# A change to a kernel

A Trainium2 kernel in raw Bass. Each change is traced through the code before it is run; then its result is given, and at the end why.

## The inputs

From the reference program:

~~~python
kernel_name = 'mk_gnn_preln_d2_gnn_r8_5cfd81'
~~~

The reference program's inputs, by name, type and shape:

~~~text
x: float32 [6250, 128]
src: int32 [206250]
dst: int32 [206250]
edge_attr_128: float32 [206250, 128]
edge_weight: float32 [206250]
L0_gnn_kernel: float32 [128, 128]
L0_gnn_bias: float32 [128]
L1_gnn_W_fwd: float32 [256, 128]
L1_gnn_b_fwd: float32 [128]
L1_gnn_W_back: float32 [256, 128]
L1_gnn_b_back: float32 [128]
L1_gnn_gamma: float32 [128]
L1_gnn_beta: float32 [128]
~~~

## The kernel

This version passes the check below. Parts that the changes do not touch are left out, as marked.

~~~python
from contextlib import ExitStack
import numpy as np
import concourse.bass as bass
from concourse import mybir
F32 = mybir.dt.float32
BF16 = mybir.dt.bfloat16
I16 = mybir.dt.int16
I32 = mybir.dt.int32
ALU = mybir.AluOpType
ACT = mybir.ActivationFunctionType
AX_X = mybir.AxisListType.X
N = 6250
E = 206250
F = 128
P = 128
NP, NT = 125, 50
J = 8
GE = P * J
NG = 2 * -(-E // (2 * GE))
EP = NG * GE
FULL = E // GE
EC = EP // P
ROWFULL, ROWTAIL = divmod(E, EC)
TAILP, TAILJ = divmod(E - FULL * GE, J)
PADKEY = N
SPARE = N + 1
ROWS = 6400
REC = 4
K = 4
LN_EPS = 1e-5
AGG_EPS = 1e-7
SLOPE = 0.01
WJ = 2 * J
SLOTS = 64
STEP = 4
NEAR = 16 * -(-(E // STEP + 1) // 16)
TILES = ROWS // P
HI = -(-N // P)
SUPER = TILES // 2
PAIRS = P
HH = 2 * HI
ROUND = 12582912.0
NODE_CUTS = (slice(0, 120), slice(120, NP))
EDGE_CUTS = (slice(0, 112), slice(112, ROWFULL))
def semaphores(nc, ctx, prefix):
    taken = []
    def sem(name):
        taken.append(nc.alloc_semaphore(prefix + name))
        return taken[-1]
    def clear():
        nc.clear_and_free_semaphores(taken)
        nc.all_engine_barrier()
    ctx.callback(clear)
    return sem
class Net:
    pass
def setup_and_degrees(nc, d):
    with ExitStack() as ctx:
        sb = lambda name, shape, dt=F32: ctx.enter_context(nc.sbuf_tensor(name, shape, dt))
        sem = semaphores(nc, ctx, "setup_")
        CUT = 10
# ... lines 62 to 67 left out
        rec = sb("rec", [P, NG, REC, J])
# ... lines 69 to 106 left out
        step = sem("step")
        stored = sem("stored")
        cleared = sem("cleared")
        AT, THEN = 20, 36
        SECTIONS = ((1, AT, "offsets"), (AT, THEN, "deviations"), (THEN, NG // 4, None))
        block = ctx.enter_context(nc.Block())
        @block.sync
        def _(sp):
# ... lines 115 to 139 left out
            sp.dma_start(groups(d.dst_offset), rel16[:]).then_inc(stored, 16)
            sp.dma_start(d.rec.rearrange("g p r -> p g r"), rec[:].rearrange("p g r j -> p g (r j)")).then_inc(stored, 16)
            sp.wait_ge(g_ready, 1)
            for cut in NODE_CUTS:
# ... lines 144 to 147 left out
        def _(pool):
            nc.gpsimd.memset(d.ident[:], 0.0).then_inc(ident_ready, 1)
            nc.gpsimd.memset(d.ones[:], 1.0).then_inc(iota_ready, 1)
            nc.gpsimd.iota(iota_i[:], pattern=[[1, P]], base=0, channel_multiplier=0).then_inc(iota_ready, 1)
            nc.gpsimd.iota(d.part_i[:], pattern=[[0, J]], base=0, channel_multiplier=1).then_inc(iota_ready, 1)
            pool.wait_ge(ident_ready, 1)
            nc.gpsimd.affine_select(out=d.ident[:], in_=d.ident[:], compare_op=ALU.not_equal, fill=1.0, base=0,
# ... lines 155 to 161 left out
        def _(act):
            act.wait_ge(x_in, 32)
            for t in range(NT):
                if t >= 2:
                    act.wait_ge(sums_ready, t - 1)
                nc.scalar.activation(scratch[:, t % 2, :], x[:, t, :], ACT.Copy, accum_out=stat[:, 0, t:t + 1]).then_inc(sums_ready, 1)
            act.wait_ge(mean_ready, 1)
            for t in range(NT):
                act.wait_ge(sums_ready, NT + t - 1)
                nc.scalar.activation(scratch[:, t % 2, :], x[:, t, :], ACT.Square, bias=stat[:, 0, t:t + 1], accum_out=stat[:, 1, t:t + 1]).then_inc(sums_ready, 1)
            act.wait_ge(var_ready, 1)
            nc.scalar.activation(stat[:, 2, :], stat[:, 1, :], ACT.Sqrt).then_inc(std_ready, 1)
# ... lines 174 to 179 left out
        def _(dve):
            count = [0]
            def link(ins):
                count[0] += 1
                ins.then_inc(done, 1)
                dve.wait_ge(done, count[0])
# ... lines 186 to 213 left out
            nc.vector.tensor_copy(w_parts[:, 2, :, :], twice(row_f[:]))
            nc.vector.tensor_copy(numbers[:], d.iota[:]).then_inc(parts_ready, 1)
            dve.wait_ge(parts_ready, 1)
            def offsets():
                dve.wait_ge(base_ready, 1)
                link(nc.vector.tensor_copy(base_b[:], spread[:, 0:NG]))
                nc.vector.tensor_copy(d.base_i[:], base_b[0:1, :])
                nc.vector.tensor_tensor(rel_f, dst_f, base_b[:].unsqueeze(2).to_broadcast([P, NG, J]), ALU.subtract).then_inc(rec_ready, 1)
                dve.wait_ge(rec_ready, 1)
                nc.vector.tensor_copy(rel16[:], rel_f).then_inc(rec_ready, 1)
# ... lines 224 to 228 left out
                dve.wait_ge(sums_ready, NT)
                nc.vector.tensor_scalar(stat[:, 0, :], stat[:, 0, :], -1.0 / F, None, ALU.mult).then_inc(mean_ready, 1)
            def deviations():
                dve.wait_ge(wide_summed, 1)
                nc.vector.tensor_scalar(d.windowed[:], spread[0:1, 256:257], 0.5, None, ALU.is_lt)
                dve.wait_ge(sums_ready, 2 * NT)
                nc.vector.tensor_scalar(stat[:, 1, :], stat[:, 1, :], 1.0 / F, LN_EPS, ALU.mult, ALU.add).then_inc(var_ready, 1)
                dve.wait_ge(std_ready, 1)
                link(nc.vector.reciprocal(stat[:, 1, :], stat[:, 2, :]))
                nc.vector.tensor_tensor(stat[:, 0, :], stat[:, 0, :], stat[:, 1, :], ALU.mult).then_inc(scale_ready, 1)
            def one_hots(i, h):
                n = 2 * i + h
                pair = lambda t, width: t[:, bass.ds(WJ * n, WJ), :].unsqueeze(2).to_broadcast([P, WJ, width // 2, 2])
                counted = lambda width: numbers[:, 0:width].rearrange("p (c two) -> p c two", two=2).unsqueeze(1).to_broadcast([P, WJ, width // 2, 2])
                for m, cols in enumerate((col_w[:, h, :, 3, :], col_hot[:, h, :, :])):
                    nc.vector.tensor_tensor(in_twos(cols), counted(NT), pair(col_of[:, m, :, :], NT), ALU.is_equal).then_inc(step, 1)
                    nc.vector.tensor_tensor(in_twos(row_hot[:, h, m, :, :]), counted(P), pair(row_of[:, m, :, :], P), ALU.is_equal)
                dve.wait_ge(step, 2 * n + 1)
                for part in range(3):
                    last = nc.vector.tensor_tensor(in_twos(col_w[:, h, :, part, :]), in_twos(col_w[:, h, :, 3, :]), pair(w_parts[:, part, :, :], NT), ALU.mult)
                last.then_inc(hot_ready, 1)
            one_hots(0, 0)
# ... lines 251 to 266 left out
            for part in range(3):
                link(nc.vector.tensor_tensor(deg[:], deg[:], hist[0:NP, part * NT:(part + 1) * NT], ALU.add))
            link(nc.vector.tensor_scalar(has_edge[:], deg[:], 0.0, None, ALU.is_gt))
            nc.vector.tensor_scalar(deg[:], deg[:], 1e-30, None, ALU.max).then_inc(var_ready, 1)
            dve.wait_ge(std_ready, 2)
            link(nc.vector.reciprocal(stat[:, 0, :], stat[:, 2, :]))
            link(nc.vector.tensor_tensor(d.dinv[:], stat[:, 0, :], has_edge[:], ALU.mult))
            dve.wait_ge(normed, NT)
            nc.vector.tensor_tensor(x[:], x[:], d.dinv[:].unsqueeze(2).to_broadcast([NP, NT, F]), ALU.mult).then_inc(g_ready, 1)
        @block.tensor
        def _(pe):
            def offsets():
                pe.wait_ge(rec_in, 16 * 3)
                pe.wait_ge(iota_ready, 3)
                nc.tensor.matmul(spread[:, 0:NG], d.ones[0:1, :], dst_f[0:1, :, 0], start=True, stop=True).then_inc(base_ready, 1)
                pe.wait_ge(wide_ready, 1)
                nc.tensor.matmul(spread[0:1, 256:257], wide[:, 2:3], d.ones[:, 0:1], start=True, stop=True).then_inc(wide_summed, 1)
            def chunks(i, h, first, last):
                pe.wait_ge(hot_ready, 2 * i + h + 1)
                for j in range(WJ):
                    ends = dict(start=first and j == 0, stop=last and j == WJ - 1)
                    nc.tensor.matmul(hist[:, 0:4 * NT], row_hot[:, h, 0, j, :], col_w[:, h, j, :, :].rearrange("p s n -> p (s n)"), **ends)
                    done_with = nc.tensor.matmul(hist_dst[:, 0:NT], row_hot[:, h, 1, j, :], col_hot[:, h, j, :], **ends)
                done_with.then_inc(hist_ready if last else hot_used, 1)
            chunks(0, 0, True, False)
            chunks(0, 1, False, False)
            for begin, end, then in SECTIONS:
                with pe.Fori(begin, end) as i:
                    chunks(i, 0, False, False)
                    chunks(i, 1, False, False)
                if then == "offsets":
                    offsets()
            chunks(NG // 4, 0, False, True)
def edge_pass(nc, d, name, rows_from, row_at, key_row, tables, weighted=False, attr=False, window_sums=False):
    width = tables[0].shape[1]
    windowed = row_at is None
    key_lin = (d.src_key, d.dst_key)[key_row]
    with ExitStack() as ctx:
        sb = lambda nm, shape, dt=F32: ctx.enter_context(nc.sbuf_tensor(f"{name}_{nm}", shape, dt))
        sem = semaphores(nc, ctx, name + "_")
        rec = sb("rec", [P, 2, REC, J])
        key_b = sb("key_b", [P, 2, P, J], I16)
        same = sb("same", [P, 2, J, P])
        earlier = sb("earlier", [P, J, P])
        before = sb("before", [P, J])
        to_f = sb("to_f", [P, J])
        to_i = sb("to_i", [P, 2, J], I32)
        pay = sb("pay", [P, 2, J, F])
        sums = sb("sums", [P, 2, J, width])
        if not windowed:
            at_i = sb("at_i", [P, 2, J], I32)
            rows = sb("rows", [P, 2, J, F])
        if attr:
            attrs = sb("attrs", [P, 2, J, F])
        if windowed:
            rel_b = sb("rel_b", [P, 2, P, J], BF16)
            window = sb("window", [P, 2, F])
            spread_hot = sb("spread_hot", [P, 2, J, P])
            sum_hot = sb("sum_hot", [P, 2, J, P])
        B = 4
        bank, row_bank, win_bank = d.bank[0:B], d.bank[4:6], d.bank[6:8]
        rec_in = [sem(f"rec_in{h}") for h in range(2)]
        key_in = [sem(f"key_in{h}") for h in range(2)]
        at_in = [sem(f"at_in{h}") for h in range(2)]
        attr_in = [sem(f"attr_in{h}") for h in range(2)]
        tail_in = sem("tail_in")
        rel_in = [sem(f"rel_in{h}") for h in range(2)]
        window_in = [sem(f"window_in{h}") for h in range(2)]
        rows_in = [[sem(f"rows_in{h}_{j}") for j in range(J)] for h in range(2)] if not windowed else None
        spread_ready, same_ready, sum_ready = sem("spread_ready"), sem("same_ready"), sem("sum_ready")
        step, to_ready = sem("step"), sem("to_ready")
        row_ready = sem("row_ready")
        paid = sem("paid")
        summed = sem("summed")
        group_done = sem("group_done")
        window_added = sem("window_added")
        staged = sem("staged")
        turns, load_turns = sem("turns"), sem("load_turns")
        added = [sem(f"added{k}") for k in range(K)]
        per_table = J // K
        LAST = NG // 2 - 1
        block = ctx.enter_context(nc.Block())
        def loop(eng, half):
            half(0, 0, True)
            half(0, 1, True)
            with eng.Fori(1, LAST) as i:
                half(i, 0, False)
                half(i, 1, False)
            half(LAST, 0, False)
            half(LAST, 1, False)
        def group_at(g):
            return slice(g * GE, (g + 1) * GE) if isinstance(g, int) else bass.ds(g * GE, GE)
        @block.sync
        def _(sp):
            def half(i, h, first):
                g = 2 * i + h
                if not first:
                    sp.wait_ge(to_ready, g - 1)
                    sp.sem_inc(load_turns, 1)
                    sp.wait_ge(paid, J * (g - 1))
                    sp.sem_inc(load_turns, 1)
                everywhere = lambda a: a[group_at(g)].rearrange("(o e) -> o e", o=1).to_broadcast([P, GE])
                flat = lambda t: t[:, h, :, :].rearrange("p q j -> p (q j)")
                sp.dma_start(rec[:, h, :, :].rearrange("p r j -> p (r j)"),
                             d.rec[bass.ds(g, 1), :, :].rearrange("o p r -> (o p) r")).then_inc(rec_in[h], 16)
                if windowed:
                    sp.dma_start(flat(rel_b), everywhere(d.dst_offset)).then_inc(rel_in[h], 16)
                sp.dma_start(flat(key_b), everywhere(key_lin)).then_inc(key_in[h], 16)
                if not first:
                    sp.wait_ge(group_done, g - 1)
                    sp.sem_inc(load_turns, 1)
                if windowed:
                    base = sp.value_load(d.base_i[0:1, bass.ds(g, 1)], min_val=0, max_val=N)
                    sp.dma_start(window[:, h, :], rows_from[bass.ds(base, P), :]).then_inc(window_in[h], 16)
                if not windowed:
                    sp.dma_start(at_i[:, h, :], row_at[group_at(g)].rearrange("(p j) -> p j", j=J)).then_inc(at_in[h], 16)
                if attr and not (isinstance(g, int) and g == FULL):
                    sp.dma_start(flat(attrs), d.edge_attr[group_at(g), :].rearrange("(p j) f -> p (j f)", j=J)).then_inc(attr_in[h], 16)
                if attr and isinstance(g, int) and g == FULL:
                    at = g * GE + TAILP * J
                    sp.dma_start(flat(attrs[0:TAILP]), d.edge_attr[g * GE:at, :].rearrange("(p j) f -> p (j f)", j=J)).then_inc(attr_in[h], 16)
                    sp.dma_start(attrs[TAILP:TAILP + 1, h, 0:TAILJ, :].rearrange("p j f -> p (j f)"),
                                 d.edge_attr[at:E, :].rearrange("(p j) f -> p (j f)", p=1)).then_inc(tail_in, 16)
            loop(sp, half)
        @block.gpsimd
        def _(pool):
            def gather(i, h, j, first):
# ... lines 394 to 399 left out
                        pool.wait_ge(group_done, g - 1)
                        pool.wait_ge(paid, J * (g - 1))
                    pool.sem_inc(turns, 1)
                nc.gpsimd.indirect_dma_start(
                    out=rows[:, h, j, :], out_offset=None, in_=rows_from,
                    in_offset=bass.IndirectOffsetOnAxis(ap=at_i[:, h, j:j + 1], axis=0)).then_inc(rows_in[h][j], 16)
            def scatter(i, h, j, first):
                g = 2 * i + h
                if j == 0:
                    pool.wait_ge(to_ready, g + 1)
                pool.wait_ge(staged, J * g + j + 1)
                if not (first and h == 0 and j < K):
                    pool.wait_ge(added[j % K], 16 * (per_table * g + j // K))
                pool.sem_inc(turns, 1)
                nc.gpsimd.indirect_dma_start(
                    out=tables[j % K], out_offset=bass.IndirectOffsetOnAxis(ap=to_i[:, h, j:j + 1], axis=0),
                    in_=sums[:, h, j, :], in_offset=None, compute_op=ALU.add).then_inc(added[j % K], 16)
            for j in range(J):
                gather(0, 0, j, True)
            for j in range(J):
                gather(0, 1, j, True)
                scatter(0, 0, j, True)
            with pool.Fori(1, NG // 2) as i:
                for j in range(J):
                    gather(i, 0, j, False)
                    scatter(i - 1, 1, j, False)
                for j in range(J):
                    gather(i, 1, j, False)
                    scatter(i, 0, j, False)
            for j in range(J):
                scatter(LAST, 1, j, False)
            for k in range(K):
                pool.wait_ge(added[k], 16 * per_table * NG)
        @block.vector
        def _(dve):
            def add_window(g, h):
                dve.wait_ge(group_done, g + 1)
                base = dve.value_load(d.base_i[0:1, bass.ds(g, 1)], min_val=0, max_val=N)
                if not isinstance(g, int) or g > 0:
                    dve.wait_ge(window_added, g)
                at = bass.ds(base, P)
                nc.vector.tensor_tensor(d.attr_sums[:, at], d.attr_sums[:, at], win_bank[h][:, 0:P], ALU.add).then_inc(window_added, 1)
            def half(i, h, first):
                g = 2 * i + h
                dve.wait_ge(rec_in[h], 16 * (i + 1))
                if not first:
                    dve.wait_ge(group_done, g - 1)
                per_edge = lambda r: rec[:, h, r, :].unsqueeze(2).to_broadcast([P, J, P])
                by_chunk = lambda t: t[:, h, :, :].rearrange("p q j -> p j q")
                if windowed:
                    dve.wait_ge(rel_in[h], 16 * (i + 1))
                    nc.vector.tensor_scalar(spread_hot[:, h, :, :], by_chunk(rel_b), d.part[:, 0:1], None, ALU.is_equal).then_inc(spread_ready, 1)
                dve.wait_ge(key_in[h], 16 * (i + 1))
                nc.vector.tensor_tensor(same[:, h, :, :], by_chunk(key_b), per_edge(key_row), ALU.is_equal).then_inc(same_ready, 1)
                if windowed:
                    nc.vector.tensor_tensor(sum_hot[:, h, :, :], d.iota[:].unsqueeze(1).to_broadcast([P, J, P]), per_edge(2),
                                            ALU.is_equal).then_inc(sum_ready, 1)
                dve.wait_ge(same_ready, g + 1)
                nc.vector.tensor_tensor(earlier[:], same[:, h, :, :], d.before_me[:].unsqueeze(1).to_broadcast([P, J, P]), ALU.mult).then_inc(step, 1)
                nc.vector.tensor_tensor(to_f[:], d.spare[:], rec[:, h, key_row, :], ALU.subtract)
                dve.wait_ge(step, 5 * g + 1)
                nc.vector.reduce_sum(before[:], earlier[:], AX_X).then_inc(step, 1)
                dve.wait_ge(step, 5 * g + 2)
                nc.vector.tensor_scalar(before[:], before[:], 0.0, None, ALU.is_gt).then_inc(step, 1)
                dve.wait_ge(step, 5 * g + 3)
                nc.vector.tensor_tensor(to_f[:], to_f[:], before[:], ALU.mult).then_inc(step, 1)
                dve.wait_ge(step, 5 * g + 4)
                nc.vector.tensor_tensor(to_f[:], to_f[:], rec[:, h, key_row, :], ALU.add).then_inc(step, 1)
                dve.wait_ge(step, 5 * g + 5)
                if not first:
                    for k in range(K):
                        dve.wait_ge(added[k], 16 * per_table * (g - 1))
                nc.vector.tensor_copy(to_i[:, h, :], to_f[:]).then_inc(to_ready, 1)
                dve.wait_ge(to_ready, g + 1)
                if windowed and not (first and h == 0):
                    add_window(g - 1, 1 - h)
            loop(dve, half)
            if windowed:
                add_window(NG - 1, 1)
        @block.tensor
        def _(pe):
            def half(i, h, first):
                g = 2 * i + h
                def spread(j):
                    if not windowed or j >= J:
                        return
                    if not (first and h == 0 and j < 2):
                        pe.wait_ge(paid, J * g + j - 1)
                    nc.tensor.matmul(row_bank[j % 2][:, 0:F], spread_hot[:, h, j, :], window[:, h, :], start=True, stop=True).then_inc(row_ready, 1)
                if windowed:
                    pe.wait_ge(spread_ready, g + 1)
                    pe.wait_ge(window_in[h], 16 * (i + 1))
                spread(0)
                spread(1)
                pe.wait_ge(same_ready, g + 1)
                if windowed:
                    pe.wait_ge(sum_ready, g + 1)
                    if not first:
                        pe.wait_ge(window_added, g - 1)
                if attr:
                    pe.wait_ge(attr_in[h], 16 * (i + 1))
                    if isinstance(i, int) and g == FULL:
                        pe.wait_ge(tail_in, 16)
                for j in range(J):
                    ends = dict(start=(j == 0), stop=(j == J - 1))
                    if window_sums:
                        nc.tensor.matmul(win_bank[h][:, 0:P], attrs[:, h, j, :], sum_hot[:, h, j, :], **ends)
                    pe.wait_ge(paid, J * g + j + 1)
                    if not (first and h == 0 and j < B):
                        pe.wait_ge(staged, J * g + j + 1 - B)
                    last = nc.tensor.matmul(bank[j % B][:, 0:F], same[:, h, j, :], pay[:, h, j, :], start=True, stop=True)
                    if attr:
                        last = nc.tensor.matmul(bank[j % B][:, F:2 * F], same[:, h, j, :], attrs[:, h, j, :], start=True, stop=True)
                    last.then_inc(summed, 1)
                    spread(j + 2)
                pe.wait_ge(summed, J * (g + 1))
                pe.sem_inc(group_done, 1)
            loop(pe, half)
        @block.scalar
        def _(act):
            def half(i, h, first):
                g = 2 * i + h
                def make_pay(j):
                    if j >= J:
                        return
                    if j == 0:
                        act.wait_ge(rec_in[h], 16 * (i + 1))
                        if not first:
                            act.wait_ge(group_done, g - 1)
                    if windowed:
                        act.wait_ge(row_ready, J * g + j + 1)
                        row = row_bank[j % 2][:, 0:F]
                    else:
                        act.wait_ge(rows_in[h][j], 16 * (i + 1))
                        row = rows[:, h, j, :]
                    if weighted:
                        nc.scalar.activation(pay[:, h, j, :], row, ACT.Copy, scale=rec[:, h, 3, j:j + 1]).then_inc(paid, 1)
                    else:
                        nc.scalar.copy(pay[:, h, j, :], row).then_inc(paid, 1)
                make_pay(0)
                for j in range(J):
                    make_pay(j + 1)
                    act.wait_ge(summed, J * g + j + 1)
                    if not first:
                        act.wait_ge(added[j % K], 16 * (per_table * (g - 2) + j // K + 1))
                    nc.scalar.copy(sums[:, h, j, :], bank[j % B][:, 0:width]).then_inc(staged, 1)
            loop(act, half)
def gcn_nodes(nc, d):
    with ExitStack() as ctx:
        sb = lambda name, shape, dt=F32: ctx.enter_context(nc.sbuf_tensor("n1_" + name, shape, dt))
        sem = semaphores(nc, ctx, "n1_")
        HT = NT // 2
        PB = 3
# ... lines 553 to 561 left out
        EC = E // NP
# ... lines 563 to 598 left out
        def _(sp):
            def load_part(n):
                r, k = divmod(n, K)
                if n >= PB:
                    sp.wait_ge(part_used, n - PB + 1)
                for cut in NODE_CUTS:
                    sp.dma_start(part[cut, n % PB, :, :], half(nodes(d.tab_gcn[k]), r)[cut, :, 0:F]).then_inc(part_in[n % PB], 16)
# ... lines 606 to 620 left out
            sp.dma_start(w[:], d.kernel).then_inc(w_in, 16)
            sp.dma_start(bias[:], d.bias.rearrange("(o f) -> o f", o=1).to_broadcast([NP, F])).then_inc(w_in, 16)
            for cut in NODE_CUTS:
                sp.dma_start(x[cut], nodes(d.x)[cut]).then_inc(x_in, 16)
# ... lines 625 to 638 left out
        def _(pool):
            pool.wait_ge(row_ready, 1)
            pool.sem_inc(turns, 1)
            for t in range(TILES):
                nc.gpsimd.indirect_dma_start(
                    out=near[:, t, :], out_offset=None, in_=d.near,
                    in_offset=bass.IndirectOffsetOnAxis(ap=near_row_i[:, t:t + 1], axis=0)).then_inc(near_in, 16)
        @block.vector
        def _(dve):
            count = [0]
            def link(ins):
                count[0] += 1
                ins.then_inc(done, 1)
                dve.wait_ge(done, count[0])
            def starts():
# ... lines 654 to 661 left out
                link(nc.vector.reduce_sum(tile_cnt[:], cnt_tp[:], AX_X))
                nc.vector.tensor_copy(tile_cnt_b[:], tile_cnt[:].to_broadcast([TILES, P])).then_inc(cnt_ready, 1)
                dve.wait_ge(cnt_turned, 1)
                nc.vector.tensor_copy(cnt_pt[:], cnt_turn).then_inc(cnt_copied, 1)
# ... lines 666 to 695 left out
            def add_up(r):
                dve.wait_ge(acc_in[r], 32)
                for n in range(r * K, (r + 1) * K):
                    dve.wait_ge(part_in[n % PB], 32 * (n // PB + 1))
                    nc.vector.tensor_tensor(half(acc, r), half(acc, r), part[:, n % PB, :, :], ALU.add).then_inc(part_used, 1)
                    dve.wait_ge(part_used, n + 1)
            def products(r):
                for t in range(r * HT, (r + 1) * HT):
                    dve.wait_ge(prod_ready, t + 1)
                    nc.vector.scalar_tensor_tensor(scaled[:, t % 2, :], prod[t % 2][0:NP, 0:F], d.dinv[:, t:t + 1], bias[:],
                                                   ALU.mult, ALU.add).then_inc(prod_used, 1)
                    dve.wait_ge(prod_used, t + 1)
                    nc.vector.scalar_tensor_tensor(x[:, t, :], scaled[:, t % 2, :], 0.0, x[:, t, :], ALU.max, ALU.add,
                                                   accum_out=stat[:, 0, t:t + 1]).then_inc(x1_ready, 1)
                dve.wait_ge(x1_ready, HT * (r + 1))
                here = slice(r * HT, (r + 1) * HT)
                nc.vector.tensor_scalar(stat[:, 0, here], stat[:, 0, here], -1.0 / F, None, ALU.mult).then_inc(mean_ready, 1)
            starts()
            add_up(0)
# ... lines 715 to 720 left out
            dve.wait_ge(squared, NT)
            nc.vector.tensor_scalar(stat[:, 1, :], stat[:, 1, :], 1.0 / F, LN_EPS, ALU.mult, ALU.add).then_inc(var_ready, 1)
            dve.wait_ge(std_ready, 1)
            link(nc.vector.reciprocal(stat[:, 1, :], stat[:, 2, :]))
            dve.wait_ge(mean_ready, 2)
            nc.vector.tensor_tensor(stat[:, 0, :], stat[:, 0, :], stat[:, 1, :], ALU.mult).then_inc(scale_ready, 1)
        @block.tensor
        def _(pe):
# ... lines 729 to 735 left out
            def turn(t):
                if t >= 2:
                    pe.wait_ge(accT_ready, t - 1)
                nc.tensor.transpose(turned_at(t), acc[:, t, :], d.ident[0:NP, 0:NP]).then_inc(turn_ready, 1)
            def tiles(r):
                pe.wait_ge(part_used, K * (r + 1))
                turn(r * HT)
                for t in range(r * HT, (r + 1) * HT):
                    if t + 1 < (r + 1) * HT:
                        turn(t + 1)
                    if t >= 2:
                        pe.wait_ge(prod_used, t - 1)
                    pe.wait_ge(accT_ready, t + 1)
                    nc.tensor.matmul(prod[t % 2][0:NP, 0:F], accT[:, t % 2, :], w[:], start=True, stop=True).then_inc(prod_ready, 1)
# ... lines 750 to 762 left out
        def _(act):
            def turns_of(r):
                for t in range(r * HT, (r + 1) * HT):
                    act.wait_ge(turn_ready, t + 1)
                    if t >= 2:
                        act.wait_ge(prod_ready, t - 1)
                    nc.scalar.copy(accT[:, t % 2, :], turned_at(t)).then_inc(accT_ready, 1)
            def square(r):
                act.wait_ge(mean_ready, r + 1)
                for t in range(r * HT, (r + 1) * HT):
                    if t >= 2:
                        act.wait_ge(squared, t - 1)
                    nc.scalar.activation(squares[:, t % 2, :], x[:, t, :], ACT.Square, bias=stat[:, 0, t:t + 1],
                                         accum_out=stat[:, 1, t:t + 1]).then_inc(squared, 1)
            turns_of(0)
            for n, (t0, t1) in enumerate(batches):
# ... lines 779 to 789 left out
def dense_sums(nc, d):
    with ExitStack() as ctx:
        sb = lambda nm, shape, dt=F32: ctx.enter_context(nc.sbuf_tensor("ds_" + nm, shape, dt))
        sem = semaphores(nc, ctx, "ds_")
        QN = WJ
        GOES = PAIRS // QN
        PB = 4
        BATCHES = PAIRS // PB
        PER_GO = QN // PB
        HB = 4
        BLOCKS = -(-HI // HB)
        CHUNK = 10
        CHUNKS = TILES // CHUNK
        POOL_CHUNKS = 2
# ... lines 804 to 815 left out
        B = len(pair_bank)
# ... lines 817 to 830 left out
        FIRST_GO = {1: 2, 2: 3, 4: 4, 5: 5, 6: 6, 8: 7}
        AHEAD_GO = {10: 0, 11: 1}
        wide = lambda b: min(HB, HI - b * HB)
        def cut_chunk(eng, ops, c, link):
            tiles = slice(c * CHUNK, (c + 1) * CHUNK)
            h1 = src_sums[:, c * CHUNK * F:(c + 1) * CHUNK * F].rearrange("p (t f) -> p t f", f=F)
            eng.wait_ge(h1_in[c], 16)
            link(ops.tensor_copy(parts[:, tiles, 0, :], h1))
            link(ops.tensor_tensor(h1, h1, parts[:, tiles, 0, :], ALU.subtract))
            link(ops.tensor_copy(parts[:, tiles, 1, :], h1))
            ops.tensor_tensor(parts[:, tiles, 2, :], h1, parts[:, tiles, 1, :], ALU.subtract).then_inc(parts_ready[c], 1)
            eng.wait_ge(parts_ready[c], 1)
            ops.memset(src_sums[:, c * CHUNK * F:(c + 1) * CHUNK * F], 0.0).then_inc(src_zeroed, 1)
        def loop(eng, pair_of_tiles, head=1, peeled=0):
            for i in range(head):
                pair_of_tiles(i, 0, i == 0, False)
                pair_of_tiles(i, 1, i == 0, False)
            last = SUPER // 2 - peeled
            with eng.Fori(head, last) as i:
                pair_of_tiles(i, 0, False, False)
                pair_of_tiles(i, 1, False, False)
            for i in range(last, SUPER // 2):
                pair_of_tiles(i, 0, False, False)
                pair_of_tiles(i, 1, False, False)
            pair_of_tiles(SUPER // 2, 0, False, True)
# ... lines 856 to 884 left out
            def link(ins):
                count[0] += 1
                ins.then_inc(cut, 1)
                pool.wait_ge(cut, count[0])
# ... lines 889 to 908 left out
        def _(dve):
            count = [0]
            def link(ins):
                count[0] += 1
                ins.then_inc(done, 1)
                dve.wait_ge(done, count[0])
            def one_hots(t, odd, go, first=False):
# ... lines 916 to 925 left out
                nc.vector.tensor_tensor(in_twos(lo_hot[:, go % 2, :, :]), counted(P), per_place(0, P), ALU.is_equal)
                nc.vector.tensor_tensor(in_twos(hi_hot[:, go % 2, :, :]), counted(HH), per_place(1, HH), ALU.is_equal).then_inc(hot_ready, 1)
            nc.vector.tensor_copy(ident_b[:], d.ident[:]).then_inc(ready, 1)
            link(nc.vector.tensor_copy(numbers[:], d.iota[:]))
# ... lines 930 to 953 left out
            def pairs(t, h, batch, first=False):
                go, at = divmod(batch, PER_GO)
                if at == 0:
                    pe.wait_ge(hot_ready, GOES * t + go + 1)
                if not (first and batch < B):
                    back = B if batch >= B else batch + BATCHES - max(n for n in range(BATCHES) if n % B == batch)
                    pe.wait_ge(pair_copied, BATCHES * t + batch - back + 1)
                for c in range(PB):
                    q = at * PB + c
                    last = nc.tensor.matmul(pair_bank[batch % B][:, c * HH:(c + 1) * HH], lo_hot[:, go % 2, q, :], hi_hot[:, go % 2, q, :],
                                            start=True, stop=True)
                last.then_inc(pair_ready, 1)
# ... lines 966 to 971 left out
                def turn(b):
                    if b >= BLOCKS:
                        return
                    u, v = BLOCKS * t + b, (BLOCKS * h + b) % 2
                    if not (first and h == 0 and b < 2):
                        pe.wait_ge(turn_copied, u - 1)
                    for half in range(2):
                        for k in range(wide(b)):
                            at = (half * HB + k) * P
                            ins = nc.tensor.transpose(turn_bank[v][:, at:at + P], counts[:, h, b * HB + k, half, :], ident_b[:])
                    ins.then_inc(turn_ready, 1)
# ... lines 983 to 1015 left out
            def keep_counts(t, h, batch, first=False):
                if batch == 0 and not first:
                    act.wait_ge(back_ready, BLOCKS * (t - 1))
                act.wait_ge(pair_ready, BATCHES * t + batch + 1)
                to = counts[:, h, :, :, :].rearrange("p t b q -> p (t b) q")[:, :, batch * PB:(batch + 1) * PB]
                nc.scalar.copy(to, pair_bank[batch % B][:, 0:PB * HH].rearrange("p (c k) -> p k c", c=PB)).then_inc(pair_copied, 1)
# ... lines 1022 to 1025 left out
                def keep_turned(b):
                    if b >= BLOCKS:
                        return
                    u, v = BLOCKS * t + b, (BLOCKS * h + b) % 2
                    act.wait_ge(turn_ready, u + 1)
                    if not (first and h == 0 and b < 2):
                        act.wait_ge(back_ready, u - 1)
                    n = wide(b) * P
                    nc.scalar.copy(turned[:, v, :, 0:n], turn_bank[v].rearrange("p (b q) -> p b q", b=2)[:, :, 0:n]).then_inc(turn_copied, 1)
# ... lines 1035 to 1045 left out
def clear_tables(nc, tables):
    with ExitStack() as ctx:
        sem = semaphores(nc, ctx, "clear_")
        zeroed, cleared = sem("zeroed"), sem("cleared")
        CUT = 5
        zeros = ctx.enter_context(nc.sbuf_tensor("clear_zeros", [P, ROWS // P // CUT * 2 * F], F32))
        block = ctx.enter_context(nc.Block())
        @block.gpsimd
        def _(pool):
            nc.gpsimd.memset(zeros[:], 0.0).then_inc(zeroed, 1)
        @block.sync
        def _(sp):
            sp.wait_ge(zeroed, 1)
            for t in tables:
                view = t.rearrange("(p q r) c -> p q (r c)", p=P, q=CUT)
                for q in range(CUT):
                    sp.dma_start(view[:, q, :], zeros[:, 0:view.shape[2]]).then_inc(cleared, 16)
            sp.wait_ge(cleared, 16 * CUT * len(tables))
def turn_tables(nc, d, name, tables, outs):
    with ExitStack() as ctx:
        sb = lambda nm, shape, dt=F32: ctx.enter_context(nc.sbuf_tensor(f"{name}_{nm}", shape, dt))
        sem = semaphores(nc, ctx, name + "_")
        M = len(outs)
# ... lines 1069 to 1077 left out
            def block_of_rows(b):
                at = bass.ds(b * P, P)
                for k in range(K):
                    sp.dma_start(part[:, k, :], tables[k][at, 0:M * F]).then_inc(loaded, 16)
                sp.wait_ge(folded, M * (b + 1))
                sp.sem_inc(store_turns, 1)
                for m, out in enumerate(outs):
                    sp.dma_start(out[:, at], stage[:, m, :]).then_inc(stored, 16)
# ... lines 1086 to 1090 left out
        def _(dve):
            with dve.Fori(0, ROWS // P) as b:
                dve.wait_ge(loaded, 16 * K * (b + 1))
                nc.vector.reduce_sum(total[:], part[:].rearrange("p k f -> p f k"), AX_X).then_inc(added, 1)
        @block.tensor
        def _(pe):
            with pe.Fori(0, ROWS // P) as b:
                pe.wait_ge(added, b + 1)
                for m in range(M):
                    last = nc.tensor.transpose(turn[m][:, 0:P], total[:, m * F:(m + 1) * F], d.ident[:])
                last.then_inc(turned, 1)
        @block.scalar
        def _(act):
            def keep(b, first):
                act.wait_ge(turned, b + 1)
                if not first:
                    act.wait_ge(stored, 16 * M * b)
                for m in range(M):
                    nc.scalar.copy(stage[:, m, :], turn[m][:, 0:P]).then_inc(folded, 1)
            keep(0, True)
            with act.Fori(1, ROWS // P) as b:
                keep(b, False)
def load_sums(nc, d):
    with ExitStack() as ctx:
        sem = semaphores(nc, ctx, "load_")
# ... lines 1116 to 1119 left out
        def _(sp):
            sp.dma_start(d.src_sums[:, 0:N], d.src_t[:, 0:N]).then_inc(loaded, 16)
            for h in range(2):
                sp.dma_start(d.src_attr_half(h), d.table_half(0, h)).then_inc(acc_in, 16)
            for k in range(1, K):
                for h in range(2):
                    if k >= 2:
                        sp.wait_ge(part_used, 2 * (k - 2) + h + 1)
                    sp.dma_start(d.part_half(h), d.table_half(k, h)).then_inc(part_in[h], 16)
            sp.wait_ge(part_used, 2 * (K - 1))
            sp.dma_start(d.attr_by_dst[:, 0:N], d.attr_t[:, 0:N]).then_inc(loaded, 16)
            sp.wait_ge(loaded, 32)
        @block.vector
        def _(dve):
            dve.wait_ge(acc_in, 32)
            for k in range(1, K):
                for h in range(2):
                    dve.wait_ge(part_in[h], 16 * k)
                    if k >= 2:
                        dve.wait_ge(part_used, 2 * (k - 2) + h + 1)
                    nc.vector.tensor_tensor(d.src_attr_half(h), d.src_attr_half(h), d.part_half(h), ALU.add).then_inc(part_used, 1)
def last_nodes(nc, d):
    with ExitStack() as ctx:
        sb = lambda name, shape, dt=F32: ctx.enter_context(nc.sbuf_tensor("n2_" + name, shape, dt))
        sem = semaphores(nc, ctx, "n2_")
# ... lines 1145 to 1157 left out
        B = len(prod)
        HT = NT // 2
        SKEW = HT + 4
# ... lines 1161 to 1171 left out
        def _(sp):
            for m, a in enumerate((d.w_back[F:2 * F, :], d.w_back[0:F, :], d.w_fwd[F:2 * F, :], d.w_fwd[0:F, :])):
                sp.dma_start(w[:, m, :], a).then_inc(w_in, 16)
            for m, a in enumerate((d.b_back, d.b_fwd, d.gamma, d.beta)):
                sp.dma_start(per_feature[:, m, :], a.rearrange("(o f) -> o f", o=1).to_broadcast([NP, F])).then_inc(w_in, 16)
            sp.dma_start(row_sums[:], d.row_t[:, 0:N]).then_inc(row_in, 16)
            for cut in NODE_CUTS:
# ... lines 1179 to 1187 left out
        def _(pool):
            pool.wait_ge(w_in, 16 * 8)
            pool.wait_ge(x1_in, 32)
            nc.gpsimd.tensor_tensor(x1[:], x1[:], per_feature[:, 3, :].unsqueeze(1).to_broadcast([NP, NT, F]), ALU.add).then_inc(beta_added, 1)
        @block.vector
        def _(dve):
            count = [0]
            def link(ins):
                count[0] += 1
                ins.then_inc(done, 1)
                dve.wait_ge(done, count[0])
# ... lines 1199 to 1201 left out
            def add_biases(t):
                dve.wait_ge(prod_ready, t + 1)
                nc.vector.scalar_tensor_tensor(biased[:, t % 2, :], per_feature[:, 0, :], d.cnt_src[:, t:t + 1], prod[t % B][0:NP, 0:F],
                                               ALU.mult, ALU.add).then_inc(prod_used, 1)
            for r in range(2):
                for t in range(r * HT, (r + 1) * HT):
                    add_biases(t)
                    dve.wait_ge(prod_used, t + 1)
                    nc.vector.scalar_tensor_tensor(agg[:, t, :], per_feature[:, 1, :], d.cnt_dst[:, t:t + 1], biased[:, t % 2, :],
                                                   ALU.mult, ALU.add).then_inc(agg_ready, 1)
                    dve.wait_ge(agg_ready, t + 1)
                    nc.vector.scalar_tensor_tensor(leaky[:, t % 2, :], agg[:, t, :], SLOPE, agg[:, t, :], ALU.mult, ALU.max).then_inc(leaky_ready, 1)
                    dve.wait_ge(leaky_ready, t + 1)
                    if t == 0:
                        dve.wait_ge(h1_in, 32)
                    nc.vector.scalar_tensor_tensor(agg[:, t, :], leaky[:, t % 2, :], per_count[:, t:t + 1], h1[:, t, :], ALU.mult, ALU.add,
                                                   accum_out=stat[:, 0, t:t + 1]).then_inc(sum_ready, 1)
                dve.wait_ge(sum_ready, HT * (r + 1))
                here = slice(r * HT, (r + 1) * HT)
                nc.vector.tensor_scalar(stat[:, 0, here], stat[:, 0, here], -1.0 / F, None, ALU.mult).then_inc(mean_ready, 1)
            dve.wait_ge(squared, NT)
            nc.vector.tensor_scalar(stat[:, 1, :], stat[:, 1, :], 1.0 / F, LN_EPS, ALU.mult, ALU.add).then_inc(var_ready, 1)
            dve.wait_ge(std_ready, 1)
            link(nc.vector.reciprocal(stat[:, 1, :], stat[:, 2, :]))
            dve.wait_ge(mean_ready, 2)
            nc.vector.tensor_tensor(stat[:, 0, :], stat[:, 0, :], stat[:, 1, :], ALU.mult).then_inc(scale_ready, 1)
            dve.wait_ge(beta_added, 1)
            dve.wait_ge(scale_ready, 1)
# ... lines 1230 to 1232 left out
            for n, r in enumerate((1, 0)):
                if r == 0:
                    dve.wait_ge(normed, HT)
                nc.vector.tensor_tensor(half(agg, r), half(agg, r), per_feature[:, 2, :].unsqueeze(1).to_broadcast([NP, HT, F]), ALU.mult).then_inc(scaled, 1)
                dve.wait_ge(scaled, n + 1)
                nc.vector.tensor_tensor(half(agg, r), half(agg, r), half(x1, r), ALU.add).then_inc(out_ready, 1)
        @block.tensor
        def _(pe):
            def turn(t):
                if t >= NT:
                    return
                if t >= 2:
                    pe.wait_ge(turn_copied, t - 1)
                nc.tensor.transpose(turned[t % 2][:, 0:NP], d.src_attr[:, t, :], d.ident[0:NP, 0:NP]).then_inc(turn_ready, 1)
# ... lines 1247 to 1261 left out
        def _(act):
            def square(t):
                act.wait_ge(mean_ready, t // HT + 1)
                if t >= 2:
                    act.wait_ge(squared, t - 1)
                nc.scalar.activation(squares[:, t % 2, :], agg[:, t, :], ACT.Square, bias=stat[:, 0, t:t + 1],
                                     accum_out=stat[:, 1, t:t + 1]).then_inc(squared, 1)
            for t in range(NT):
                act.wait_ge(turn_ready, t + 1)
# ... lines 1271 to 1282 left out
def program(nc, d):
    dram = lambda name, shape, dt=F32: nc.dram_tensor(name, shape, dt).ap()
# ... lines 1285 to 1288 left out
    d.rec = dram("edge_records", (NG, P, REC * J))
# ... lines 1290 to 1296 left out
    with ExitStack() as ctx:
        sb = lambda name, shape, dt=F32: ctx.enter_context(nc.sbuf_tensor(name, shape, dt))
# ... lines 1299 to 1303 left out
        d.iota = sb("iota", [P, P])
        d.part_i = sb("part_i", [P, J], I32)
        d.part = sb("part", [P, J])
        d.before_me = sb("before_me", [P, P])
# ... lines 1308 to 1313 left out
        d.bank = [ctx.enter_context(nc.psum_tensor(f"bank{b}", [P, 512], F32)) for b in range(8)]
        with nc.sbuf_tensor("attr_sums", [F, ROWS], F32) as d.attr_sums:
# ... lines 1316 to 1322 left out
        with ExitStack() as inner:
            wide = lambda name, shape: inner.enter_context(nc.sbuf_tensor(name, shape, F32))
# ... lines 1325 to 1327 left out
            HT = NT // 2
# ... lines 1329 to 1342 left out
INPUTS = {"x": "x", "src": "src", "dst": "dst", "edge_attr_128": "edge_attr", "edge_weight": "w", "L0_gnn_kernel": "kernel",
          "L0_gnn_bias": "bias", "L1_gnn_W_fwd": "w_fwd", "L1_gnn_b_fwd": "b_fwd", "L1_gnn_W_back": "w_back",
          "L1_gnn_b_back": "b_back", "L1_gnn_gamma": "gamma", "L1_gnn_beta": "beta"}
def kernel(**inputs):
# ... lines 1347 to 1351 left out
    for name, short in INPUTS.items():
        a = np.ascontiguousarray(inputs[name])
        arrays[f"in_{name}"] = a
        d.__dict__[short] = nc.dram_tensor(f"in_{name}", a.shape, mybir.dt.from_np(a.dtype), kind="ExternalInput").ap()
    d.out = nc.dram_tensor("out", (N, F), F32, kind="ExternalOutput").ap()
# ... lines 1357 to 1359 left out
~~~

## The check

Each version is built for the chip and then run in the instruction-level simulator with its race detector on. The run must end, and the outputs must be finite and agree with the reference within bounds. A version can fail by a data race, a semaphore race, a deadlock, NaN or inf, wrong values, a read of memory that it has not written, or a refusal by the build. The simulator fills memory that was never written with NaN and refuses most reads of bytes that still belong to an earlier tile.

## Change 1, to the kernel above

~~~diff
--- before.py
+++ after.py
@@ -325,6 +325,7 @@
             sum_hot = sb("sum_hot", [P, 2, J, P])
         B = 4
         bank, row_bank, win_bank = d.bank[0:B], d.bank[4:6], d.bank[6:8]
+        iota_ps, before_me_ps = win_bank[0][:, P:2 * P], win_bank[1][:, P:2 * P]
         rec_in = [sem(f"rec_in{h}") for h in range(2)]
         key_in = [sem(f"key_in{h}") for h in range(2)]
         at_in = [sem(f"at_in{h}") for h in range(2)]
@@ -334,7 +335,7 @@
         window_in = [sem(f"window_in{h}") for h in range(2)]
         rows_in = [[sem(f"rows_in{h}_{j}") for j in range(J)] for h in range(2)] if not windowed else None
         spread_ready, same_ready, sum_ready = sem("spread_ready"), sem("same_ready"), sem("sum_ready")
-        step, to_ready = sem("step"), sem("to_ready")
+        step, to_ready, consts = sem("step"), sem("to_ready"), sem("consts")
         row_ready = sem("row_ready")
         paid = sem("paid")
         summed = sem("summed")
@@ -439,6 +440,9 @@
                     dve.wait_ge(window_added, g)
                 at = bass.ds(base, P)
                 nc.vector.tensor_tensor(d.attr_sums[:, at], d.attr_sums[:, at], win_bank[h][:, 0:P], ALU.add).then_inc(window_added, 1)
+            nc.vector.tensor_copy(iota_ps, d.iota[:]).then_inc(consts, 1)
+            nc.vector.tensor_copy(before_me_ps, d.before_me[:]).then_inc(consts, 1)
+            dve.wait_ge(consts, 2)
             def half(i, h, first):
                 g = 2 * i + h
                 dve.wait_ge(rec_in[h], 16 * (i + 1))
@@ -450,22 +454,22 @@
                     dve.wait_ge(rel_in[h], 16 * (i + 1))
                     nc.vector.tensor_scalar(spread_hot[:, h, :, :], by_chunk(rel_b), d.part[:, 0:1], None, ALU.is_equal).then_inc(spread_ready, 1)
                 dve.wait_ge(key_in[h], 16 * (i + 1))
-                nc.vector.tensor_tensor(same[:, h, :, :], by_chunk(key_b), per_edge(key_row), ALU.is_equal).then_inc(same_ready, 1)
+                for j in range(J):
+                    last = nc.vector.tensor_scalar(same[:, h, j, :], key_b[:, h, :, j], rec[:, h, key_row, j:j + 1], None, ALU.is_equal)
+                last.then_inc(same_ready, 1)
                 if windowed:
-                    nc.vector.tensor_tensor(sum_hot[:, h, :, :], d.iota[:].unsqueeze(1).to_broadcast([P, J, P]), per_edge(2),
+                    nc.vector.tensor_tensor(sum_hot[:, h, :, :], iota_ps.unsqueeze(1).to_broadcast([P, J, P]), per_edge(2),
                                             ALU.is_equal).then_inc(sum_ready, 1)
-                dve.wait_ge(same_ready, g + 1)
-                nc.vector.tensor_tensor(earlier[:], same[:, h, :, :], d.before_me[:].unsqueeze(1).to_broadcast([P, J, P]), ALU.mult).then_inc(step, 1)
                 nc.vector.tensor_tensor(to_f[:], d.spare[:], rec[:, h, key_row, :], ALU.subtract)
-                dve.wait_ge(step, 5 * g + 1)
-                nc.vector.reduce_sum(before[:], earlier[:], AX_X).then_inc(step, 1)
-                dve.wait_ge(step, 5 * g + 2)
-                nc.vector.tensor_scalar(before[:], before[:], 0.0, None, ALU.is_gt).then_inc(step, 1)
-                dve.wait_ge(step, 5 * g + 3)
-                nc.vector.tensor_tensor(to_f[:], to_f[:], before[:], ALU.mult).then_inc(step, 1)
-                dve.wait_ge(step, 5 * g + 4)
+                for j in range(J):
+                    last = nc.vector.scalar_tensor_tensor(earlier[:, j, :], key_b[:, h, :, j], rec[:, h, key_row, j:j + 1], before_me_ps,
+                                                          ALU.is_equal, ALU.mult, accum_out=before[:, j:j + 1])
+                last.then_inc(step, 1)
+                dve.wait_ge(step, 3 * g + 1)
+                nc.vector.scalar_tensor_tensor(to_f[:], before[:], 0.0, to_f[:], ALU.is_gt, ALU.mult).then_inc(step, 1)
+                dve.wait_ge(step, 3 * g + 2)
                 nc.vector.tensor_tensor(to_f[:], to_f[:], rec[:, h, key_row, :], ALU.add).then_inc(step, 1)
-                dve.wait_ge(step, 5 * g + 5)
+                dve.wait_ge(step, 3 * g + 3)
                 if not first:
                     for k in range(K):
                         dve.wait_ge(added[k], 16 * per_table * (g - 1))
~~~

### Trace

1. The diff hunk by hunk.
- Hunk 1 adds `iota_ps` and `before_me_ps`: columns 128:256 of `win_bank[0]` (bank 6) and `win_bank[1]` (bank 7).
- Hunk 2 adds the semaphore `consts`.
- Hunk 3 adds two VectorE copies, SBUF to PSUM, and `dve.wait_ge(consts, 2)` before the group loop.
- Hunk 4 makes `same` with eight `tensor_scalar` calls. It moves the `sum_hot` input to `iota_ps` and makes `earlier` and `before` with eight `scalar_tensor_tensor` calls that read `before_me_ps`. One fused step replaces the threshold and the multiply. `step` goes from five to three per group, and a wait on `same_ready` goes.

2. Space and shape of the PSUM views. A bank is [128, 512] fp32, 2 KiB per partition. Columns 128:256 are bytes 512 to 1023. The window sums use `win_bank[h][:, 0:P]`, bytes 0 to 511, so no byte is shared. The copies write fp32, four bytes, which the Trainium skill's PSUM page allows from VectorE. No SBUF is added.

3. Are the constants written before they are read? `tensor_copy(iota_ps, d.iota[:])` and `tensor_copy(before_me_ps, d.before_me[:])` each add 1 to `consts`, and the same queue waits for 2 before any half. Both sources are SBUF tensors of `program` that the old code read in the same places; the lines filling them are partly left out. PE cannot write bank 6 or 7 earlier in this block, since its window matmuls follow `pe.wait_ge(same_ready, g + 1)`, which VectorE raises after the copies. Closed.

4. Can the window matmuls erase the constants? The first has `start=(j == 0)`. On the PSUM page, that clears the written bits over the whole bank but not the data, and VectorE reads see the data. Columns 128:256 keep their values. Closed.

5. Operands of `same`: `key_b[:, h, :, j]` is [128, 128] int16 with a step of 8 elements; the scalar is `rec[:, h, key_row, j:j + 1]`, [128, 1] fp32; the output row is 128 wide. Keys up to 6250 are exact in fp32. `last.then_inc(same_ready, 1)` keeps one increment per group, on the eighth call of one in-order queue, so PE's `wait_ge(same_ready, g + 1)` keeps its count.

6. `key_b` is now read by the later `earlier` calls too. Does the reload still wait for them? SP loads group g into `key_b[:, h]` after `sp.wait_ge(to_ready, g - 1)`. At g = 2 that is 1, raised by group 0's `tensor_copy(to_i...)`, which follows the waits on `step` 1, 2 and 3. `step` 1 is raised by the last `key_b` reader. For a middle g = 100 the value is 99, so group 98 is complete; for g = 201 it is 200. Closed.

7. The `step` count: group 0 waits 1, 2, 3; group 1 waits 4, 5, 6; group 201 waits 604, 605, 606. Three increments per group match `3 * g + 1` to `3 * g + 3`. The subtract into `to_f` precedes the eight accumulating calls, and the fused call waits on the last of those. The next group's subtract follows the wait that covers the `to_i` copy. The removed `dve.wait_ge(same_ready, g + 1)` guarded VectorE's own read of `same`, which is gone. Closed.

8. Values of `before`: each call forms equality times `before_me_ps` and gives an accumulator output. Printed calls in `products` take a row sum through `accum_out` with ops `max, add`. That a call ending in `mult` also sums is not settled by those lines; the Trainium skill does not say which reduction `scalar_tensor_tensor` uses. If it sums, `before[:, j]` equals the old `reduce_sum`, and the fused `is_gt, mult` equals the two removed calls. This stays a small doubt. Each call has one PSUM tensor input, so the one-PSUM-input limit is kept.

9. Who else touches bank 6 while VectorE reads `iota_ps`? With window sums on, PE runs `nc.tensor.matmul(win_bank[h][:, 0:P], attrs[:, h, j, :], sum_hot[:, h, j, :], **ends)`, eight per group, into bank 6 for even g and bank 7 for odd g, all 128 partitions. VectorE's half g waits only `group_done` at `g - 1`, so groups up to g - 2 are finished on PE and group g - 1 may be running.
- Group 0: VectorE raises `sum_ready` to 1, then reads bank 7 in `earlier`. PE may start on bank 6. Different banks.
- Group 1: `first` is true, so there is no `group_done` wait before `sum_hot`. VectorE needs `rec_in[1]`, `rel_in[1]` and `key_in[1]`, then reads `iota_ps` in bank 6. PE's group 0 writes bank 6 through j = 0 to 7, paced by `paid`. Nothing orders that read against those matmuls.

10. Middle trip, g = 2: VectorE waits `group_done` 1, so group 0 is done, while PE may be in group 1, writing bank 7. The eight `scalar_tensor_tensor` calls read `before_me_ps` in bank 7 then. `add_window(1, 1)` waits `group_done` 2, but stands after those reads in the half. At g = 3 `sum_hot` reads bank 6 while PE may write it for group 2. The last, g = 201, reads bank 6 against group 200. The overlap recurs on every trip.

11. Does any semaphore close it from the PE side? `pe.wait_ge(window_added, g - 1)` at group g - 1 would ask only `g - 2`: that orders PE after the old window addition, not after VectorE's reads for group g. `same_ready` and `sum_ready` for group g - 1 also precede those reads. No wait closes either direction. In the old code, win banks were touched by VectorE only in `add_window`, after `group_done` of that very group, and PE's reuse waited on `window_added`.

12. Is disjoint width enough? The PSUM page states that two engines on one bank and quadrant at once raise `PSUM_COLLISION`, even at disjoint columns, with reads mostly returning wrong data. Here all four quadrants are shared. The check counts a bank conflict as a data race. A non-windowed pass has no window matmul in these banks, so it is unaffected. The calls that choose `window_sums` are in left-out lines of `program`, but `add_window` in a windowed pass reads exactly these banks, and only this matmul writes columns 0:128.

13. Weighing: PE's window matmuls of group g - 1 against VectorE's reads of the constants in the same bank for group g are unordered from g = 1 onward and probably overlap in time, since VectorE works one group ahead. The accumulator reduction is a lesser doubt, met only in the values. The forecast is a PSUM bank conflict in the windowed pass; a pass would need a detector that looks at bytes alone.

Verdict before the run: it fails with a data race (chance of passing: 22 in 100).

### Result

The version failed with a data race.

~~~text
PsumBankConflict: PSUM bank conflict (core 0): DVE READ(bank6) and the earlier PE WRITE(bank6) both use PSUM bank 6, partitions 0-31, and nothing orders them: the earlier instruction is PE instruction #3249 and engine DVE is only synchronized with PE instructions through #3234.
Prior Instruction I-2014 :  PE Matmult out=[dt.float32@bank6_set:[[512, 128], [1, 128]]] in=[dt.float32@gw_sum_hot_set+384:[[2048, 128], [1, 128]], dt.float32@gw_attrs_set+384:[[2048, 128], [1, 128]]] start_tensor_calc=False stop_tensor_calc=False tile_size=(128, 128) tile_position=(0, 0) 
Current Instruction I-1692 : DVE TensorTensor out=[dt.float32@gw_sum_hot_set+1024:[[2048, 128], [1, 1024]]] in=[dt.float32@bank6_set+128:[[512, 128], [0, 8], [1, 128]], dt.float32@gw_rec_set+48:[[64, 128], [1, 8], [0, 128]]] op=AluOpType.is_equal  update:S[gw_sum_ready]++1
~~~

## Trying a fix

Step 9 found it: DVE's `sum_hot` read of bank6 at h = 1 (`+1024`) is unordered with PE's h = 0, j = 3 window matmul (`+384`). Step 10 names bank 7 likewise. Both constants need banks PE never writes; `B = 2` frees banks 2 and 3 without serialising VectorE.

~~~diff
--- before.py
+++ after.py
@@ -324,7 +324,7 @@
             spread_hot = sb("spread_hot", [P, 2, J, P])
             sum_hot = sb("sum_hot", [P, 2, J, P])
-        B = 4
+        B = 2
         bank, row_bank, win_bank = d.bank[0:B], d.bank[4:6], d.bank[6:8]
-        iota_ps, before_me_ps = win_bank[0][:, P:2 * P], win_bank[1][:, P:2 * P]
+        iota_ps, before_me_ps = d.bank[2][:, 0:P], d.bank[3][:, 0:P]
         rec_in = [sem(f"rec_in{h}") for h in range(2)]
         key_in = [sem(f"key_in{h}") for h in range(2)]
~~~

Only VectorE touches banks 2 and 3 in `edge_pass` now. `J` is a multiple of 2, so `bank[j % B]` and the `staged` wait still match across groups. ScalarE issues `make_pay(j)` after staging item j - 2, so the stricter wait adds no cycle. No space is added. The main remaining risk is step 8: `accum_out` under `mult` may not sum, which the race would have hidden and which would give wrong values. Chance of passing: 77 in 100.

The patched version passed the check.

The run confirms that the patched version passes; it was not run on a chip. The patch cures the fault: VectorE alone uses banks 2 and 3 in this pass, and the constants stay in PSUM. Banks that PE never writes are one cure and not a need: waits that order VectorE's reads and PE's window matmuls would satisfy the rule too. It gives up two of the four `bank` buffers. The tighter `staged` wait adds hardly any order, since ScalarE already stages item j - 2 before it issues `make_pay(j)`. The forecast's doubt over `accum_out` brought no failure.

## Why change 1 failed

The rule that decides the case, stated on the PSUM page, goes by bank and 32-partition quadrant, not by bytes. The kernel before the change kept to it by reading `d.iota` and `d.before_me` in SBUF; VectorE touched these banks only in `add_window`, after `group_done` of that group.

A chip would be harmed where the accesses overlap in time: the PSUM page measured `PSUM_COLLISION`, status 1004 and mostly wrong reads. That is not run here.

The trace in hindsight. The forecast was right, and by the true cause. Steps 9 and 12 decided it and hold. The trace named only the overlap with group g - 1. At odd g the reads of `before_me_ps` in bank 7 are also unordered with PE's window matmuls of group g itself, since `sum_ready` is raised before those reads; the patch removes that overlap too. Step 8 left open whether `accum_out` sums after `ALU.mult`; the patched version keeps those calls and agrees with the reference within bounds. Only the `is_gt` test uses `before`, and a maximum would pass it too if `d.before_me` holds only 0 and 1 (its fill is left out), so the run does not prove a sum. Step 3 rested in part on left-out lines for the fills of `d.iota` and `d.before_me`; step 12 did so for the calls that choose `window_sums`.

To carry over. When constants move into PSUM, check every other engine's use of the same bank and 32-partition quadrants, including work of the same group and of the group before, rather than whether the columns overlap. Accesses by two engines that share both need an order.
